# A change to a kernel

A Trainium2 kernel in raw Bass. Each change is traced through the code before it is run; then its result is given, and at the end why.

## The inputs

From the reference program:

~~~python
kernel_name = 'mk_adaln_d2_jaxref_r8_0a7223'
~~~

The reference program's inputs, by name, type and shape:

~~~text
L0_attn_x: float32 [4, 512, 256]
L0_attn_Wq: float32 [256, 256]
L0_attn_Wkv: float32 [32, 256]
L0_attn_Wo: float32 [256, 256]
L0_ffn_router_weight: float32 [64, 256]
L0_ffn_router_bias: float32 [64]
L0_ffn_expert_bias: float32 [64, 256]
L0_c: float32 [4, 256]
L0_wmod: float32 [256, 1536]
L1_attn_Wq: float32 [2048, 256]
L1_attn_Wk: float32 [2048, 256]
L1_attn_Wv: float32 [2048, 256]
L1_attn_Wo: float32 [256, 2048]
L1_attn_gq: float32 [128]
L1_attn_gk: float32 [128]
L1_ffn_lut: float32 [16]
L1_ffn_gate_idx: int32 [688, 256]
L1_ffn_up_idx: int32 [688, 256]
L1_ffn_down_idx: int32 [256, 688]
L1_c: float32 [4, 256]
L1_wmod: float32 [256, 1536]
~~~

## The kernel

This version passes the check below. Parts that the changes do not touch are left out, as marked.

~~~python
from contextlib import ExitStack
import concourse.bass as bass
from concourse import mybir
F32 = mybir.dt.float32
F32R = mybir.dt.float32r
BF16 = mybir.dt.bfloat16
I32 = mybir.dt.int32
ALU = mybir.AluOpType
ACT = mybir.ActivationFunctionType
AX = mybir.AxisListType
P = 128
NB = 4
SEQ = 512
QT = SEQ // P
D = 256
KT = D // P
NH = 16
HD0 = 16
HD1 = 128
HG = 4
NG = NH // HG
ITEMS = HG * QT
ITEMS0 = NH * QT
NE = 64
TOPK = 8
INTER = 688
MT = -(-INTER // P)
LAST = INTER - (MT - 1) * P
LUT = 16
NMOD = 6
SA, CA, GA, SB, CB, GB = range(NMOD)
LATER_MODS = ((0, 1), (0, 2), (1, 0), (1, 1), (1, 2))
NEWTON = 3
NORM_PARTS = 11 + NEWTON
EPS = 1e-5
NEG = -1e30
Q_SLOT = (0, 0, 0, 1, 1, 2)
K_SLOT = (0, 1, 2, 0, 1, 0)
SLOTS = len(Q_SLOT)
SHIFT = SLOTS * HD0
TURN = 23
VALUE = TURN + 2
AFTER = VALUE + 2
VW = 32
LAG1 = 3
SCORE_BANKS = (3, 4, 2)
ORDER = (0, 3, 1, 2)
class Chain:
    def __init__(self, eng, sem):
        self.eng, self.sem, self.base, self.n = eng, sem, 0, 0
    def begin(self, base):
        self.base, self.n = base, 0
    def mark(self, ins):
        self.n += 1
        ins.then_inc(self.sem, 1)
    def wait(self):
        self.eng.wait_ge(self.sem, self.base + self.n)
    def step(self, ins):
        self.mark(ins)
        self.wait()
def rsqrt_seed(dve, ch, y, t, v):
    ch.step(dve.tensor_scalar(t.bitcast(I32), v.bitcast(I32), 1, None, ALU.arith_shift_right))
    ch.mark(dve.tensor_scalar(y.bitcast(I32), t.bitcast(I32), -1.0, float(0x5F3759DF), ALU.mult, ALU.add))
def rsqrt_newton(dve, ch, y, t, v):
    ch.wait()
    ch.step(dve.tensor_tensor(t, y, y, ALU.mult))
    ch.step(dve.scalar_tensor_tensor(out=t, in0=t, scalar=-0.5, in1=v, op0=ALU.mult, op1=ALU.mult))
    ch.mark(dve.scalar_tensor_tensor(out=y, in0=t, scalar=1.5, in1=y, op0=ALU.add, op1=ALU.mult))
def at_step(n, lag, b, new, old):
    if n >= lag:
        return (n - lag, b) if new else (None, None)
    return (n - lag + ITEMS0, b - 1) if old else (None, None)
def f32(ap):
    return ap.bitcast(F32)
def build(nc, a, out):
    x_v = a["x"].rearrange("b (t p) d -> p (b t) d", p=P)
    out_v = out.rearrange("b (t p) d -> p (b t) d", p=P)
    q_parts = nc.dram_tensor("q_parts", (3, D, NB * SEQ), BF16).ap()
    h1_saved = nc.dram_tensor("h1_saved", (NB, P, 2 * KT * SEQ), F32).ap()
    wffn_saved = nc.dram_tensor("wffn_saved", (P, 2 * KT * INTER + MT * D), F32).ap()
    with ExitStack() as top:
        sems = {}
        def sem(name):
            if name not in sems:
                sems[name] = top.enter_context(nc.semaphore(name))
            return sems[name]
        def sb(stack, name, shape, dt=F32):
            return stack.enter_context(nc.sbuf_tensor(name, shape, dt))
        bank = [top.enter_context(nc.psum_tensor(f"bank{i}", [P, 512], F32)) for i in range(8)]
        x = sb(top, "x", [P, NB * QT, D])
        mod1 = sb(top, "mod1", [P, NB, NMOD, D])
        identf = sb(top, "identf", [P, P])
        identb = sb(top, "identb", [P, P], BF16)
        maskb = sb(top, "maskb", [P, P], BF16)
        maskT = sb(top, "maskT", [P, P], BF16)
        pad = sb(top, "pad", [P, 96])
        hN = sb(top, "hN", [P, QT, D])
        hH = sb(top, "hH", [P, KT, SEQ], F32R)
        hL = sb(top, "hL", [P, KT, SEQ], F32R)
        gqk = sb(top, "gqk", [P, 3])
        stats = sb(top, "stats", [P, QT, 6])
        mv = sb(top, "mv", [P, QT, 2])
        sm = sb(top, "sm", [P, 4, 2 * ITEMS])
        negmax = sb(top, "negmax", [P, ITEMS0])
        sums = sb(top, "sums", [P, ITEMS0])
        rsum = sb(top, "rsum", [P, ITEMS0])
        probs = sb(top, "probs", [P, 4, SEQ])
        ytmp = sb(top, "ytmp", [P, 2, D])
        s0 = ExitStack()
        wmod = sb(s0, "wmod", [P, 2, KT, NMOD * D])
        qhi = sb(s0, "qhi", [P, 2, SEQ], BF16)
        qmi = sb(s0, "qmi", [P, 2, SEQ], BF16)
        qlo = sb(s0, "qlo", [P, 2, SEQ], BF16)
        cB = sb(s0, "cB", [P, 2, KT, 1, P])
        qst = sb(s0, "qst", [P, NH * SEQ], BF16)
        mod = [sb(s0, "mod0", [P, NB, NMOD, D]), mod1]
        cT = sb(s0, "cT", [P, 2, KT, NB])
        sc = sb(s0, "sc", [P, 2, KT, NB])
        ones = sb(s0, "ones", [P, P])
        cB0 = sb(s0, "cB0", [P, KT, NB, P])
        W0N = D + P + HD0 + D + NE
        w0 = sb(s0, "w0", [P, KT, W0N])
        w0H = sb(s0, "w0H", [P, KT, W0N], F32R)
        w0L = sb(s0, "w0L", [P, KT, W0N], F32R)
        WQ, WK, WV, WO, WR = (slice(o, o + n) for o, n in
                              ((0, D), (D, P), (D + P, HD0), (D + P + HD0, D), (2 * D + P + HD0, NE)))
        ebias = sb(s0, "ebias", [NE, D])
# ... lines 128 to 130 left out
        nmr = sb(s0, "nmr", [P, HG, QT])
        q32 = probs[:, 0:KT, :]
        sgn = hN[:, 0:2, :]
        kst = sb(s0, "kst", [P, NB * SEQ], BF16)
# ... lines 135 to 181 left out
        def xb(b, t, n=1):
            return x[:, bass.ds(b * QT + t, n), :]
        def modb(l, b, c):
            return mod[l][:, bass.ds(b, 1), c, :]
        def mm3(pe, o, wH, wL, mH, mL, start, stop):
            pe.matmul(o, wL, mH, start=start, stop=False)
            pe.matmul(o, wH, mL, start=False, stop=False)
            return pe.matmul(o, wH, mH, start=False, stop=stop)
        class Norm:
            def __init__(self, name, layer, c, s):
                self.layer, self.c, self.s = layer, c, s
                self.h, self.tp, self.hi, self.lo = (sem(f"{name}_{w}") for w in ("h", "tp", "hi", "lo"))
            def dve(self, dve, ch, b, r):
                for part in range(NORM_PARTS):
                    self.dve_part(part, dve, ch, b, r)
            def dve_part(self, part, dve, ch, b, r, high=hH, low=hL):
# ... lines 198 to 217 left out
                elif part < 6 + NEWTON:
                    ch.wait()
                    for i in range(QT)[half(part - 4 - NEWTON)]:
                        last = dve.tensor_scalar(hN[:, i, :], xb(b, i), mv[:, i, 0:1], sm[:, 2, i:i + 1],
                                                 ALU.subtract, ALU.mult)
                    ch.mark(last)
                elif part < 8 + NEWTON:
                    ch.wait()
                    h = hN[:, half(part - 6 - NEWTON), :]
                    ch.mark(dve.tensor_tensor(h, h, m.to_broadcast([P, QT // 2, D]), ALU.mult))
                elif part < 10 + NEWTON:
                    ch.wait()
# ... lines 230 to 237 left out
            def act(self, act, r, free, high=hH):
                free()
                for k in range(KT):
                    act.wait_ge(self.tp, r * KT + k + 1)
                    act.activation(high[:, k, :], bank[6 + k][:, :], ACT.Copy).then_inc(self.hi, 1)
            def pe(self, pe, r):
                pe.wait_ge(self.h, (r + 1) * 2)
                for k in range(KT):
                    for t in range(QT):
                        last = pe.transpose(bank[6 + k][:, t * P:(t + 1) * P], hN[:, t, k * P:(k + 1) * P],
                                            identf[:, :])
                    last.then_inc(self.tp, 1)
            def wait_ready(self, pe, r):
                pe.wait_ge(self.lo, (r + 1) * KT)
# ... lines 252 to 278 left out
        tr_pe, tr_act = sem("qkT_pe"), sem("qkT_ready")
        s1_pe, max1, exp1, nrm1, t1_pe, ev1, pv1, o1_hi, o1_lo, y1_pe, x1_add = map(
            sem, ("scores1", "max1", "exp1", "normed1", "turned1", "pT1_ready", "pv1", "o1_hi", "o1_lo",
                  "y1_pe", "x1_added"))
        rsum0, y2_gated = sem("rsum0"), sem("y2_gated")
        y1_gated, rsum1 = sem("y1_gated"), sem("rsum1")
        f_loaded, f_zero, f_hi, f_lo = map(sem, ("f_loaded", "f_zero", "f_hi", "f_lo"))
        gu_pe, f_silu, f_h, f_hhi, f_hlo, y2_pe, x2_add, stored = map(
            sem, ("gateup_pe", "silu", "f_h", "f_h_hi", "f_h_lo", "y2_pe", "x2_added", "stored"))
        carriers = [0]
        def vector_carrier(dve):
            dve.memset(pad[:, carriers[0]:carriers[0] + 1], 0.0)
            carriers[0] += 1
        def tensor_carrier(pe, o):
            pe.matmul(o, identb[:, :], identb[:, :], start=True, stop=True)
# ... lines 294 to 317 left out
            def load_q(b, g):
                for s, part in enumerate(Q_SLOT):
                    sp.dma_start(qst[s * HD0:(s + 1) * HD0, g * HG * SEQ:(g + 1) * HG * SEQ].rearrange("d (h t) -> d h t", h=HG),
                                 q_parts[part].rearrange("(h d) t -> d h t", d=HD0)[:, g * HG:(g + 1) * HG, bass.ds(b * SEQ, SEQ)]
                                 ).then_inc(q_loaded[g], 16)
# ... lines 323 to 328 left out
            def load_w1(g):
                sp.dma_start(wg[:, :, :], a["wqkv"][g].rearrange("p (k n) -> p k n", k=3 * KT)).then_inc(w1_loaded, 16)
                sp.dma_start(wo[:, :, :], a["wo1"][g].rearrange("(h p) n -> p h n", p=P)).then_inc(w1_loaded, 16)
            def load_h1(b):
                sp.dma_start(f32(hH[:, :, :]).rearrange("p k t -> p (k t)"), h1_saved[b, :, 0:KT * SEQ]).then_inc(h1_loaded, 16)
                sp.dma_start(f32(hL[:, :, :]).rearrange("p k t -> p (k t)"), h1_saved[b, :, KT * SEQ:]).then_inc(h1_loaded, 16)
# ... lines 335 to 340 left out
            def load_later_h1(g):
                with sp.Fori(1, NB) as b:
                    sp.wait_ge(p1_pe, (g * NB + b) * 3 * QT)
                    load_h1(b)
# ... lines 345 to 357 left out
        def _(pool):
# ... lines 359 to 373 left out
            def link(ins):
                n[0] += 1
                ins.then_inc(gat, 1)
                pool.wait_ge(gat, n[0])
# ... lines 378 to 384 left out
            for i, (src, rows, o, cols, at) in enumerate(jobs):
# ... lines 386 to 395 left out
                for j in range(LUT):
                    link(pool.tensor_scalar(tmp if j else acc, part, float(j), lut[0:rows, j:j + 1],
                                            ALU.is_equal, ALU.mult))
                    if j:
                        link(pool.tensor_tensor(acc, acc, tmp, ALU.add))
# ... lines 401 to 423 left out
        def _(act):
            act.wait_ge(loaded_c, 16)
            act.activation(sc[:, :, :, :], cT[:, :, :, :], ACT.Silu).then_inc(silu_c, 1)
            def copy_mod(u, o, l, b, c):
                act.wait_ge(mod_pe, u + 1)
                for j in range(2):
                    last = act.activation(mod[l][:, b, 2 * c + j, :], o[:, j * D:(j + 1) * D], ACT.Copy,
                                          bias=1.0 if 2 * c + j in (CA, CB) else 0.0)
                last.then_inc(mod_done, 1)
# ... lines 433 to 487 left out
            def split_w1(g):
                act.wait_ge(w1_loaded, (g + 1) * 32)
                act.wait_ge(p1_pe, g * NB * 3 * QT)
                for c in range(3 * KT):
                    act.activation(wgH[:, c, :], wg[:, c, :], ACT.Copy).then_inc(w1_hi, 1)
                act.wait_ge(y1_pe, g * NB * 2)
                for c in range(HG):
                    act.activation(woH[:, c, :], wo[:, c, :], ACT.Copy).then_inc(w1_hi, 1)
            def steps0(b, scores=False, values=False, after=False, end=False):
                for n in range(ITEMS0):
                    for t in range(QT):
                        i, batch = at_step(n, 4 + t, b, scores, values)
                        if i is not None and i % ITEMS == ITEMS - 1:
                            g = i // ITEMS
                            act.wait_ge(nm_pe, batch * NG + g + 1)
                            to = qst[SHIFT:P, g * HG * SEQ:(g + 1) * HG * SEQ].rearrange("p (h t q) -> p h t q", h=HG, t=QT)
                            act.activation(to[:, :, t, :], bank[4][SHIFT:P, :].rearrange("p (h q) -> p h q", h=HG),
                                           ACT.Copy, scale=kmask[SHIFT:P, 4 + t:5 + t]).then_inc(nm_ready, 1)
                    i, batch = at_step(n, TURN, b, scores, values)
                    if i is not None:
                        w = SEQ - i % QT * P
                        act.wait_ge(st_pe, batch * ITEMS0 + i + 1)
                        act.wait_ge(pv0, batch * ITEMS0 + max(i - 3, 0))
                        act.activation(probs[:, i % 4, 0:w], bank[2 + i % 2][:, 0:w], ACT.Exp).then_inc(exp0, 1)
                    i, batch = at_step(n, VALUE, b, scores, values)
                    if i == 0:
                        act.wait_ge(pv0, batch * ITEMS0)
                        act.activation(vS[:, :, 0:HD0], v0[:, bass.ds(batch * QT, QT), :], ACT.Copy).then_inc(v_moved, 1)
                    i, batch = at_step(n, VALUE + 1, b, scores, values)
                    if i is not None and i % ITEMS == ITEMS - 1:
                        act.wait_ge(pv0, batch * ITEMS0 + i + 1)
                        act.wait_ge(o_turned, batch * NG + i // ITEMS)
                        act.activation(oRaw[:, :], bank[5][:, :], ACT.Copy).then_inc(o_copied, 1)
                    i, batch = at_step(n, AFTER, b - 1, after, end)
                    if i is not None:
                        after0(i, batch, isinstance(batch, int) and batch == NB - 1)
# ... lines 524 to 534 left out
            def rounds1(g):
                with act.Fori(0, NB) as b:
# ... lines 537 to 543 left out
                    for u in range(2 * QT):
# ... lines 545 to 547 left out
                        act.activation(dst, bank[u % 3][:, :].rearrange("p (h t) -> p h t", h=HG), ACT.Copy,
                                       scale=1.0 if u % 2 else gqk[:, 2:3]).then_inc(tr_act, 1)
                    for s in range(ITEMS + LAG1 + 2):
                        if s < ITEMS:
                            i = s
                            n = (ORDER[i % QT] + 1) * P
                            act.wait_ge(max1, it * ITEMS + i + 1)
                            act.wait_ge(t1_pe, it * ITEMS + max(i - 3, 0))
                            act.activation(probs[:, i % 4, 0:n], bank[SCORE_BANKS[i % 3]][:, 0:n], ACT.Exp,
                                           bias=negmax[:, i:i + 1], accum_out=sums[:, i:i + 1]).then_inc(exp1, 1)
                        i = s - LAG1
                        if 0 <= i < ITEMS:
                            h, t = i // QT, ORDER[i % QT]
                            act.wait_ge(t1_pe, it * ITEMS + i + 1)
                            act.wait_ge(pv1, it * HG + max(h - 1, 0))
                            at = t * (t + 1) // 2 * P
                            act.activation(pT1[:, h % 2, at:at + (t + 1) * P], bank[5 + i % 2][:, 0:(t + 1) * P],
                                           ACT.Copy).then_inc(ev1, 1)
                        i = s - LAG1 - 2
                        if i >= 0 and i % QT == QT - 1:
                            h = i // QT
# ... lines 569 to 575 left out
            def swiglu(b, following):
                for m in range(MT):
                    act.wait_ge(gu_pe, b * MT + m + 1)
                    act.wait_ge(f_h, b * MT + max(m - 1, 0))
                    act.activation(sg[:, m % 2, :], bank[2 * (m % 2)][:, :], ACT.Silu).then_inc(f_silu, 1)
                    act.wait_ge(f_h, b * MT + m + 1)
                    act.wait_ge(y2_pe, b * 2)
                    act.activation(hmH[:, m, :], hf[:, m % 2, :], ACT.Copy).then_inc(f_hhi, 1)
                if following is not None:
                    norm_f1.act(act, following, lambda: act.wait_ge(gu_pe, following * MT))
# ... lines 586 to 591 left out
        def _(dve):
# ... lines 593 to 595 left out
            for k in range(KT):
                for b in range(NB):
                    last = dve.tensor_scalar(cB0[:, k, b, :], ones[:, :], sc[:, 0, k, b:b + 1], None, ALU.mult)
            last.then_inc(cb_ready, 1)
            norm_ch, ch = chains[1], chains[0]
            def norm_parts(b):
                norm_ch.begin(b * NORM_STEPS)
                for part in range(NORM_PARTS - 1):
                    norm_a0.dve_part(part, dve, norm_ch, b, b)
                assert norm_ch.n == NORM_STEPS, norm_ch.n
            def qkv0(b, following):
# ... lines 607 to 620 left out
                dve.wait_ge(k_hi, b + 1)
                kb, lo = bank[2][:, :], probs[:, 2, :]
                hb, mb = qst[:, 0:SEQ], qst[:, SEQ:2 * SEQ]
                ch.step(dve.tensor_tensor(lo, kb, hb, ALU.subtract))
                ch.step(dve.tensor_copy(mb, lo))
                ch.step(dve.tensor_tensor(lo, lo, mb, ALU.subtract))
                ch.step(dve.tensor_scalar(lo, lo, kmask[:, 2:3], kmask[:, 3:4], ALU.mult, ALU.add))
                ch.step(dve.scalar_tensor_tensor(out=lo, in0=mb, scalar=kmask[:, 1:2], in1=lo, op0=ALU.mult, op1=ALU.add))
                dve.scalar_tensor_tensor(out=kst[:, bass.ds(b * SEQ, SEQ)], in0=hb, scalar=kmask[:, 0:1], in1=lo,
                                         op0=ALU.mult, op1=ALU.add).then_inc(k_read, 1)
                assert ch.n == QK0_STEPS, ch.n
            dve.wait_ge(loaded_x0, 16)
# ... lines 633 to 643 left out
            def after0(n, b, last):
# ... lines 645 to 648 left out
                if n in (0, 2):
# ... lines 650 to 652 left out
                    sign, mag = (w.rearrange("p (one c) d -> p one c d", one=1) for w in (sgn, ytmp[:, :, :]))
                    ch.step(dve.tensor_scalar(sign, g, 0.0, 2.0, ALU.is_ge, ALU.mult))
                    ch.step(dve.scalar_tensor_tensor(out=mag, in0=g, scalar=-1.0, in1=g, op0=ALU.mult, op1=ALU.max))
                    ch.step(dve.tensor_scalar(sign, sign, -1.0, None, ALU.add))
                    ch.step(dve.scalar_tensor_tensor(out=g, in0=mag, scalar=0.25, in1=sign, op0=ALU.max, op1=ALU.mult))
                elif n in (4, 5):
                    k = n - 4
                    dve.wait_ge(ot_hi, b * KT + k + 1)
                    dve.tensor_tensor(oL0[:, k, :], bank[6 + k][:, :], f32(oH0[:, k, :]), ALU.subtract).then_inc(ot_lo, 1)
                elif n in (9, 10):
                    t2 = n - 9
                    dve.wait_ge(y0_pe, b * 2 + t2 + 1)
                    ch.step(dve.tensor_tensor(ytmp[:, :, :], bank[6 + t2][:, :].rearrange("p (t d) -> p t d", d=D),
                                              modb(0, b, GA).to_broadcast([P, 2, D]), ALU.mult))
                    ch.step(dve.tensor_tensor(xb(b, 2 * t2, 2), xb(b, 2 * t2, 2), ytmp[:, :, :], ALU.add))
                elif 11 <= n < 10 + NORM_PARTS:
# ... lines 669 to 690 left out
                elif n == 35:
                    ch.step(dve.tensor_reduce(rsm[:, 3, :], ex[:, :, :], AX.X, ALU.add))
                    ch.step(dve.tensor_tensor(rsm[:, 3, :], rsm[:, 3, :], rsm[:, 2, :], ALU.mult))
                    dve.tensor_tensor(ex[:, :, :], ex[:, :, :], rsm[:, 2, :].rearrange("p (t one) -> p t one", one=1).to_broadcast([P, QT, NE]),
                                      ALU.mult).then_inc(r_w, 1)
                elif n == 41:
                    dve.wait_ge(r_y, b + 1)
                    for t in range(QT):
                        y = bank[6 + t // 2][:, (t % 2) * D:(t % 2 + 1) * D]
                        last = dve.scalar_tensor_tensor(out=hN[:, t, :], in0=hN[:, t, :], scalar=rsm[:, 3, t:t + 1], in1=y,
                                                        op0=ALU.mult, op1=ALU.add)
                    ch.step(last)
                elif n in (42, 43):
                    h = hN[:, 2 * (n - 42):2 * (n - 42) + 2, :]
                    ch.mark(dve.tensor_tensor(h, h, modb(0, b, GB).to_broadcast([P, 2, D]), ALU.mult))
                elif n in (44, 45):
                    ch.wait()
# ... lines 708 to 716 left out
            def split_w1(g, which):
                for c in range(3 * KT + HG)[which]:
                    dve.wait_ge(w1_hi, g * (3 * KT + HG) + c + 1)
                    whole, hi, lo = (w[:, c, :] for w in (wg, wgH, wgL)) if c < 3 * KT else (
                        w[:, c - 3 * KT, :] for w in (wo, woH, woL))
                    dve.tensor_tensor(lo, whole, f32(hi), ALU.subtract).then_inc(w1_lo, 1)
            def steps0(b, scores=False, values=False, after=False, end=False):
                for n in range(ITEMS0):
                    if scores:
                        w = (n % QT + 1) * P
                        dve.wait_ge(s0_pe, b * ITEMS0 + n + 1)
                        dve.tensor_reduce(negmax[:, n:n + 1], bank[n % 2][:, 0:w], AX.X, ALU.max,
                                          negate=True).then_inc(max0, 1)
                    i, batch = at_step(n, 1, b, scores, values)
                    if i is not None and i % ITEMS == ITEMS - 1:
                        g = i // ITEMS
                        nm = negmax[:, g * ITEMS:(g + 1) * ITEMS].rearrange("p (h t) -> p h t", t=QT)
                        hi, mi, lo = (nmp[:, :, SHIFT + j * QT:SHIFT + (j + 1) * QT] for j in range(3))
                        nm_ch.begin((batch * NG + g) * 3)
                        dve.wait_ge(max0, batch * ITEMS0 + i + 1)
                        dve.wait_ge(nm_pe, batch * NG + g)
                        nm_ch.step(dve.tensor_copy(hi, nm))
                        nm_ch.mark(dve.tensor_tensor(nmr[:, :, :], nm, hi, ALU.subtract))
                    i, batch = at_step(n, 2, b, scores, values)
                    if i is not None and i % ITEMS == ITEMS - 1:
                        nm_ch.wait()
                        nm_ch.step(dve.tensor_copy(mi, nmr[:, :, :]))
                        dve.tensor_tensor(lo, nmr[:, :, :], mi, ALU.subtract).then_inc(nm_split, 1)
                    i, batch = at_step(n, VALUE + 2, b, scores, values)
                    if i is not None and i % ITEMS == ITEMS - 1:
                        g = i // ITEMS
                        dve.wait_ge(o_turned, batch * NG + g + 1)
                        pv = bank[4][:, :].rearrange("p (t h d) -> p t h d", t=QT, d=VW)
                        dve.reciprocal(rsum0_t[:, :, :, :], pv[:, :, :, HD0:HD0 + 1]).then_inc(rsum0, 1)
                        dve.wait_ge(rsum0, batch * NG + g + 1)
                        if g == 0:
                            dve.wait_ge(ot_pe, batch * KT)
                        dve.tensor_tensor(
                            oTok[:, :, g * HG * HD0:(g + 1) * HG * HD0].rearrange("p t (h d) -> p t h d", d=HD0),
                            pv[:, :, :, 0:HD0], rsum0_t[:, :, :, :].to_broadcast([P, QT, HG, HD0]),
                            ALU.mult).then_inc(oev0, 1)
                    i, batch = at_step(n, AFTER, b - 1, after, end)
                    if i is not None:
                        if i == ITEMS0 - AFTER:
                            resume.setdefault(i, ch.n)
                            ch.begin(batch * NB0_STEPS)
                            ch.n = resume[i]
                        after0(i, batch, isinstance(batch, int) and batch == NB - 1)
            resume, nm_ch = {}, chains[4]
            steps0(0, scores=True)
            steps0(1, scores=True, values=True, after=True)
            with dve.Fori(2, NB) as b:
                steps0(b, scores=True, values=True, after=True, end=True)
            steps0(NB, values=True, after=True, end=True)
            steps0(NB + 1, end=True)
            ch = chains[3]
            def add_y1(it, b):
                for t2 in range(2):
                    dve.wait_ge(y1_pe, it * 2 + t2 + 1)
                    dve.tensor_tensor(ytmp[:, :, :], bank[5 + t2][:, :].rearrange("p (t d) -> p t d", d=D),
                                      modb(1, b, GA).to_broadcast([P, 2, D]), ALU.mult).then_inc(y1_gated, 1)
                    dve.wait_ge(y1_gated, it * 2 + t2 + 1)
                    dve.tensor_tensor(xb(b, 2 * t2, 2), xb(b, 2 * t2, 2), ytmp[:, :, :], ALU.add).then_inc(x1_add, 1)
                    dve.wait_ge(x1_add, it * 2 + t2 + 1)
            def round1(it, before):
                ch.begin(it * N1_STEPS)
                for u in range(2 * QT):
                    dve.wait_ge(p1_act, it * 3 * QT + u + 1)
                    vector_carrier(dve)
                    for h in range(HG):
                        last = dve.bn_stats(qkst[:, u * HG + h, :], qk[:, u // 2, u % 2, h * HD1:(h + 1) * HD1])
                    last.then_inc(p1_dve, 1)
                dve.wait_ge(p1_dve, (it + 1) * 2 * QT)
                v, w = sm[:, 0, :], sm[:, 2, :]
                me, mo = qkst[:, :, 1], qkst[:, :, 4]
                ch.step(dve.tensor_tensor(v, me, me, ALU.mult))
                ch.step(dve.tensor_tensor(w, mo, mo, ALU.mult))
                ch.step(dve.tensor_tensor(v, v, w, ALU.add))
                ch.step(dve.tensor_tensor(w, qkst[:, :, 2], qkst[:, :, 5], ALU.add))
                ch.step(dve.scalar_tensor_tensor(out=v, in0=w, scalar=2.0 / HD1, in1=v, op0=ALU.mult, op1=ALU.add))
                ch.step(dve.tensor_scalar(v, v, 0.5, EPS, ALU.mult, ALU.add))
                rsqrt_seed(dve, ch, w, sm[:, 1, :], v)
                for _ in range(NEWTON):
                    rsqrt_newton(dve, ch, w, sm[:, 1, :], v)
                ch.wait()
                for u in range(2 * QT):
                    rows = qk[:, u // 2, u % 2, :].rearrange("p (h d) -> p h d", d=HD1)
                    r = sm[:, 2, u * HG:(u + 1) * HG].rearrange("p (h one) -> p h one", one=1)
                    dve.tensor_tensor(rows, rows, r.to_broadcast([P, HG, HD1]), ALU.mult).then_inc(qk_norm, 1)
                if before is not None:
                    add_y1(it - 1, before)
                for s in range(ITEMS + LAG1 + 3):
                    if s < ITEMS:
                        i, n = s, (ORDER[s % QT] + 1) * P
                        dve.wait_ge(s1_pe, it * ITEMS + i + 1)
                        dve.tensor_reduce(negmax[:, i:i + 1], bank[SCORE_BANKS[i % 3]][:, 0:n], AX.X, ALU.max,
                                          negate=True).then_inc(max1, 1)
                    i = s - 1
                    if 0 <= i < ITEMS:
                        dve.wait_ge(exp1, it * ITEMS + i + 1)
                        dve.reciprocal(rsum[:, i:i + 1], sums[:, i:i + 1]).then_inc(rsum1, 1)
                    i = s - 2
                    if 0 <= i < ITEMS:
                        n = (ORDER[i % QT] + 1) * P
                        dve.wait_ge(rsum1, it * ITEMS + i + 1)
                        dve.tensor_scalar(probs[:, i % 4, 0:n], probs[:, i % 4, 0:n], rsum[:, i:i + 1], None,
                                          ALU.mult).then_inc(nrm1, 1)
                    i = s - LAG1 - 3
                    if i >= 0 and i % QT == QT - 1:
                        h = i // QT
                        dve.wait_ge(o1_hi, it * HG + h + 1)
                        dve.tensor_tensor(oL1[:, h, :], bank[7][:, :], f32(oH1[:, h, :]),
                                          ALU.subtract).then_inc(o1_lo, 1)
                assert ch.n == N1_STEPS, ch.n
            def rounds1(g):
                round1(g * NB, None)
                with dve.Fori(1, NB) as b:
                    round1(g * NB + b, b - 1)
            with dve.Fori(0, NG - 1) as g:
                rounds1(g)
                split_w1(g + 1, slice(0, 3 * KT))
                add_y1(g * NB + NB - 1, NB - 1)
                split_w1(g + 1, slice(3 * KT, 3 * KT + HG))
            rounds1(NG - 1)
            add_y1(NG * NB - 1, NB - 1)
            ch = chains[5]
            def swiglu(b, following):
                for m in range(MT):
                    dve.wait_ge(f_silu, b * MT + m + 1)
                    dve.wait_ge(f_hlo, b * MT + max(m - 1, 0))
                    dve.tensor_tensor(hf[:, m % 2, :], bank[2 * (m % 2) + 1][:, :], sg[:, m % 2, :], ALU.mult).then_inc(f_h, 1)
                    if following is not None:
                        if m == 0:
                            ch.begin(following * NORM_STEPS)
                        for part in range(NORM_PARTS - 1)[m * 3:(m + 1) * 3]:
                            norm_f1.dve_part(part, dve, ch, following, following)
                    dve.wait_ge(f_hhi, b * MT + m + 1)
                    dve.tensor_tensor(hmL[:, m, :], hf[:, m % 2, :], f32(hmH[:, m, :]), ALU.subtract).then_inc(f_hlo, 1)
                if following is not None:
                    norm_f1.dve_part(NORM_PARTS - 1, dve, ch, following, following)
                for t2 in range(2):
                    dve.wait_ge(y2_pe, b * 2 + t2 + 1)
                    dve.tensor_tensor(ytmp[:, :, :], bank[4 + t2][:, :].rearrange("p (t d) -> p t d", d=D),
                                      modb(1, b, GB).to_broadcast([P, 2, D]), ALU.mult).then_inc(y2_gated, 1)
                    dve.wait_ge(y2_gated, b * 2 + t2 + 1)
                    dve.tensor_tensor(xb(b, 2 * t2, 2), xb(b, 2 * t2, 2), ytmp[:, :, :], ALU.add).then_inc(x2_add, 1)
                    dve.wait_ge(x2_add, b * 2 + t2 + 1)
            ch.begin(0)
            norm_f1.dve(dve, ch, 0, 0)
            assert ch.n == NORM_STEPS, ch.n
            with dve.Fori(0, NB - 1) as b:
                swiglu(b, b + 1)
            swiglu(NB - 1, None)
        @block.tensor
        def _(pe):
            def modulation(o, c_rows, l, c):
                for k in range(KT):
                    last = pe.matmul(o, c_rows[k], wmod[:, l, k, c * 2 * D:(c + 1) * 2 * D],
                                     start=(k == 0), stop=(k == KT - 1))
                last.then_inc(mod_pe, 1)
            pe.wait_ge(cb_ready, 1)
            pe.wait_ge(loaded_m0, 16)
            for b in range(NB):
                if b >= 2:
                    pe.wait_ge(mod_done, b - 1)
                modulation(bank[4 + b % 2][:, :], [cB0[:, k, b, :] for k in range(KT)], 0, 0)
            norm_a0.pe(pe, 0)
            pe.wait_ge(w0_lo, 1)
            pe.wait_ge(loaded_m, 32)
            def qkv0(b, following):
                norm_a0.wait_ready(pe, b)
                for m in range(KT + 1):
                    if m < KT:
                        pe.wait_ge(q_scaled, b * KT)
                    else:
                        pe.wait_ge(k_read, b)
                    cols = slice(m * P, (m + 1) * P)
                    for k in range(KT):
                        last = mm3(pe, bank[m][:, :], w0H[:, k, cols], w0L[:, k, cols], hH[:, k, :], hL[:, k, :],
                                   k == 0, k == KT - 1)
                    last.then_inc(qkv_pe, 1)
                pe.wait_ge(v_read, b)
                for t in range(QT):
                    rows = slice(t * P, (t + 1) * P)
                    for k in range(KT):
                        last = mm3(pe, bank[3][:, t * HD0:(t + 1) * HD0], hH[:, k, rows], hL[:, k, rows],
                                   w0H[:, k, WV], w0L[:, k, WV], k == 0, k == KT - 1)
                last.then_inc(qkv_pe, 1)
# ... lines 905 to 935 left out
                    norm_f0.wait_ready(pe, b)
                    for t in range(QT):
                        rows = slice(t * P, (t + 1) * P)
                        for k in range(KT):
                            last = mm3(pe, bank[6][:, t * NE:(t + 1) * NE], hH[:, k, rows], hL[:, k, rows],
                                       w0H[:, k, WR], w0L[:, k, WR], k == 0, k == KT - 1)
                    last.then_inc(r_pe, 1)
                elif n == 37:
                    pe.wait_ge(r_w, b + 1)
                    tensor_carrier(pe, bank[7][:, 0:P])
                    for t in range(QT):
                        last = pe.transpose(bank[7][0:NE, t * P:(t + 1) * P], ex[:, t, :], identf[:, :])
                    last.then_inc(r_tp, 1)
                elif n == 39:
                    pe.wait_ge(r_wT, b + 1)
                    for t in range(QT):
                        last = pe.matmul(bank[6 + t // 2][:, (t % 2) * D:(t % 2 + 1) * D], wT[:, t * P:(t + 1) * P], ebias[:, :],
                                         start=True, stop=True)
                    last.then_inc(r_y, 1)
                elif n == 59:
                    norm_a1.pe(pe, b)
            def steps0(b, scores=False, values=False, after=False, end=False):
                for n in range(ITEMS0):
                    if scores:
                        h, t = n // QT, n % QT
                        w = (t + 1) * P
                        if n % ITEMS == 0:
                            pe.wait_ge(q_loaded[n // ITEMS], (b + 1) * SLOTS * 16)
                        pe.wait_ge(max0, b * ITEMS0 + max(n - 1, 0))
                        pe.matmul(bank[n % 2][:, 0:w], qst[0:SHIFT, h * SEQ + t * P:h * SEQ + w],
                                  kst[0:SHIFT, bass.ds(b * SEQ, w)], start=True, stop=False)
                        pe.matmul(bank[n % 2][:, t * P:w], identb[:, :], maskb[:, :], start=False,
                                  stop=True).then_inc(s0_pe, 1)
                    i, batch = at_step(n, 3, b, scores, values)
                    if i is not None and i % ITEMS == ITEMS - 1:
                        g = i // ITEMS
                        pe.wait_ge(nm_split, batch * NG + g + 1)
                        if not isinstance(batch, int) or batch * NG + g > 0:
                            pe.wait_ge(oev0, batch * NG + g - 1)
                        for h in range(HG):
                            last = pe.matmul(bank[4][:, h * P:(h + 1) * P], nmp[:, h, :], identb[:, :], start=True, stop=True)
                        last.then_inc(nm_pe, 1)
                    i, batch = at_step(n, TURN, b, scores, values)
                    if i is not None:
                        h, k = i // QT, i % QT
                        w = SEQ - k * P
                        if i % ITEMS == 0:
                            pe.wait_ge(nm_ready, (batch * NG + i // ITEMS + 1) * QT)
                        pe.wait_ge(exp0, batch * ITEMS0 + max(i - 1, 0))
                        pe.matmul(bank[2 + i % 2][:, 0:w], kst[:, bass.ds(batch * SEQ + k * P, P)],
                                  qst[:, h * SEQ + k * P:(h + 1) * SEQ], start=True, stop=False)
                        pe.matmul(bank[2 + i % 2][:, 0:P], identb[:, :], maskT[:, :], start=False,
                                  stop=True).then_inc(st_pe, 1)
                    i, batch = at_step(n, VALUE, b, scores, values)
                    if i is not None:
                        h, k = i // QT, i % QT
                        rows = slice(h % HG * VW, (h % HG + 1) * VW)
                        if i == 0:
                            pe.wait_ge(v_moved, batch + 1)
                        if i % ITEMS == 0:
                            pe.wait_ge(o_copied, batch * NG + i // ITEMS)
                        pe.wait_ge(exp0, batch * ITEMS0 + i + 1)
                        pe.matmul(bank[5][rows, k * P:], vS[:, k, :], probs[:, i % 4, 0:SEQ - k * P],
                                  start=(k == 0), stop=(k == QT - 1)).then_inc(pv0, 1)
                    i, batch = at_step(n, VALUE + 2, b, scores, values)
                    if i is not None and i % ITEMS == ITEMS - 1:
                        pe.wait_ge(o_copied, batch * NG + i // ITEMS + 1)
                        for t in range(QT):
                            last = pe.transpose(bank[4][:, t * P:(t + 1) * P], oRaw[:, t * P:(t + 1) * P], identf[:, :])
                        last.then_inc(o_turned, 1)
                    i, batch = at_step(n, AFTER, b - 1, after, end)
                    if i is not None:
                        after0(i, batch)
            steps0(0, scores=True)
            steps0(1, scores=True, values=True, after=True)
            with pe.Fori(2, NB) as b:
                steps0(b, scores=True, values=True, after=True, end=True)
            steps0(NB, values=True, after=True, end=True)
            steps0(NB + 1, end=True)
            def out_proj1(it):
                pe.wait_ge(o1_lo, (it + 1) * HG)
                for t in range(QT):
                    rows = slice(t * P, (t + 1) * P)
                    for h in range(HG):
                        last = mm3(pe, bank[5 + t // 2][:, (t % 2) * D:(t % 2 + 1) * D], oH1[:, h, rows], oL1[:, h, rows],
                                   woH[:, h, :], woL[:, h, :], h == 0, h == HG - 1)
                    if t % 2:
                        last.then_inc(y1_pe, 1)
            def round1(g, it, first):
                pe.wait_ge(w1_lo, g * (3 * KT + HG) + (3 * KT if first else 3 * KT + HG))
                pe.wait_ge(h1_loaded, (it + 1) * 32)
                pe.wait_ge(exp1, it * ITEMS)
                for u in range(3 * QT):
                    t, c = (u // 2, u % 2) if u < 2 * QT else (u - 2 * QT, 2)
                    if u >= 3:
                        pe.wait_ge(p1_act, it * 3 * QT + u - 2)
                    else:
                        pe.wait_ge(tr_act, it * 2 * QT)
                    rows = slice(t * P, (t + 1) * P)
                    for k in range(KT):
                        w = c * KT + k
                        last = mm3(pe, bank[u % 3][:, :], hH[:, k, rows], hL[:, k, rows], wgH[:, w, :], wgL[:, w, :],
                                   k == 0, k == KT - 1)
                    last.then_inc(p1_pe, 1)
                if not first:
                    out_proj1(it - 1)
                pe.wait_ge(p1_act, (it + 1) * 3 * QT)
                for u in range(2 * QT):
                    pe.wait_ge(qk_norm, it * 2 * QT + u + 1)
                    if u >= 3:
                        pe.wait_ge(tr_act, it * 2 * QT + u - 2)
                    for h in range(HG):
                        last = pe.transpose(bank[u % 3][:, h * P:(h + 1) * P],
                                            qk[:, u // 2, u % 2, h * HD1:(h + 1) * HD1], identf[:, :])
                    last.then_inc(tr_pe, 1)
                for s in range(ITEMS + LAG1 + 1):
                    if s < ITEMS:
                        i, h, t = s, s // QT, ORDER[s % QT]
                        n = (t + 1) * P
                        if i < QT:
                            pe.wait_ge(tr_act, it * 2 * QT + 2 * (t + 1))
                        pe.wait_ge(exp1, it * ITEMS + max(i - 2, 0))
                        pe.matmul(bank[SCORE_BANKS[i % 3]][:, 0:n], qT[:, h, t * P:n], kT[:, h, 0:n], start=True, stop=False)
                        pe.matmul(bank[SCORE_BANKS[i % 3]][:, t * P:n], identb[:, :], maskb[:, :], start=False,
                                  stop=True).then_inc(s1_pe, 1)
                    i = s - LAG1
                    if 0 <= i < ITEMS:
                        t = ORDER[i % QT]
                        if i == 0:
                            pe.wait_ge(x1_add, it * 2)
                        pe.wait_ge(nrm1, it * ITEMS + i + 1)
                        pe.wait_ge(ev1, it * ITEMS + max(i - 1, 0))
                        for k in range(t + 1):
                            last = pe.transpose(bank[5 + i % 2][:, k * P:(k + 1) * P],
                                                probs[:, i % 4, k * P:(k + 1) * P], identf[:, :])
                        last.then_inc(t1_pe, 1)
                    i = s - LAG1 - 1
                    if 0 <= i and i % QT == QT - 1:
                        h = i // QT
                        pe.wait_ge(ev1, it * ITEMS + i + 1)
                        pe.wait_ge(o1_lo, it * HG + h)
                        for t in range(QT):
                            for k in range(t + 1):
                                at = (t * (t + 1) // 2 + k) * P
                                last = pe.matmul(bank[7][:, t * P:(t + 1) * P], v1[:, k, h * HD1:(h + 1) * HD1],
                                                 pT1[:, h % 2, at:at + P], start=(k == 0), stop=(k == t))
                        last.then_inc(pv1, 1)
            with pe.Fori(0, NG) as g:
                round1(g, g * NB, True)
                with pe.Fori(1, NB) as b:
                    round1(g, g * NB + b, False)
                out_proj1(g * NB + NB - 1)
            def swiglu(b, following):
                norm_f1.wait_ready(pe, b)
                for m in range(MT):
                    pe.wait_ge(f_h, b * MT + max(m - 1, 0))
                    for w in range(2):
                        for k in range(KT):
                            last = mm3(pe, bank[2 * (m % 2) + w][:, :], wguH[:, w, k, m * P:(m + 1) * P],
                                       wguL[:, w, k, m * P:(m + 1) * P], hH[:, k, :], hL[:, k, :], k == 0, k == KT - 1)
                    last.then_inc(gu_pe, 1)
                if following is not None:
                    norm_f1.pe(pe, following)
                pe.wait_ge(f_hlo, (b + 1) * MT)
                pe.wait_ge(x2_add, b * 2)
                for t in range(QT):
                    rows = slice(t * P, (t + 1) * P)
                    for m in range(MT):
                        last = mm3(pe, bank[4 + t // 2][:, (t % 2) * D:(t % 2 + 1) * D], hmH[:, m, rows], hmL[:, m, rows],
                                   wdH[:, m, :], wdL[:, m, :], m == 0, m == MT - 1)
                    if t % 2:
                        last.then_inc(y2_pe, 1)
            pe.wait_ge(f_zero, 2)
            pe.wait_ge(f_lo, 2 * KT + 2)
            norm_f1.pe(pe, 0)
            with pe.Fori(0, NB - 1) as b:
                swiglu(b, b + 1)
            swiglu(NB - 1, None)
RSQRT_STEPS = 2 + 3 * NEWTON
NORM_STEPS = 2 + 2 + RSQRT_STEPS + 2 + 2
QK0_STEPS = KT + 5
NB0_STEPS = 2 * 4 + 4 + NORM_STEPS + 1 + 2 + 4 + 1 + 4 + NORM_STEPS
N1_STEPS = 5 + 1 + RSQRT_STEPS
def kernel(**inputs):
    import numpy as np
    import concourse.bacc as bacc
    from concourse.bass_utils import run_bass_kernel_spmd
    i = {k: np.asarray(v) for k, v in inputs.items()}
    kmask = np.zeros((P, 4 + QT), np.float32)
    kmask[SHIFT:, 3] = 1
    for part in range(3):
        for t in range(QT):
            kmask[SHIFT + part * QT + t, 4 + t] = 1
    for s, part in enumerate(K_SLOT):
        kmask[s * HD0:(s + 1) * HD0, part] = 1
    wk, wv = i["L0_attn_Wkv"][:HD0], i["L0_attn_Wkv"][HD0:]
    wqkv = np.stack([i[f"L1_attn_W{c}"].T for c in "qkv"]).reshape(3, KT, P, NG, HG * HD1)
    arrays = {
        "x": i["L0_attn_x"],
        "cT": np.stack([i[f"L{l}_c"].T for l in range(2)]).reshape(2, KT, P, NB).transpose(2, 0, 1, 3),
        "wmod0": i["L0_wmod"],
        "wmod1": i["L1_wmod"],
        "wq0": i["L0_attn_Wq"].T,
        "wk0": np.tile(wk.T, (1, P // HD0)),
        "wv0": wv.T,
        "wo0": i["L0_attn_Wo"].T,
        "wr": i["L0_ffn_router_weight"].T,
        "ebias": i["L0_ffn_expert_bias"],
        "rbias": i["L0_ffn_router_bias"].reshape(1, NE),
        "kmask": kmask,
        "wqkv": wqkv.transpose(3, 2, 0, 1, 4).reshape(NG, P, 3 * KT * HG * HD1),
        "wo1": i["L1_attn_Wo"].T.reshape(NG, HG * HD1, D),
        "gqk": np.stack([i["L1_attn_gq"], i["L1_attn_gk"]], axis=1),
        "lut": i["L1_ffn_lut"].reshape(1, LUT),
        "idx_gate": i["L1_ffn_gate_idx"].T,
        "idx_up": i["L1_ffn_up_idx"].T,
        "idx_down": i["L1_ffn_down_idx"].T,
    }
    arrays = {k: np.ascontiguousarray(v) for k, v in arrays.items()}
    nc = bacc.Bacc("TRN2", target_bir_lowering=False, num_devices=1)
    aps = {k: nc.dram_tensor(f"in_{k}", v.shape, mybir.dt.from_np(v.dtype), kind="ExternalInput").ap()
           for k, v in arrays.items()}
    out = nc.dram_tensor("out", (NB, SEQ, D), F32, kind="ExternalOutput").ap()
    build(nc, aps, out)
    r = run_bass_kernel_spmd(nc, [{f"in_{k}": v for k, v in arrays.items()}], core_ids=[0])
    return r.results[0]["out"]
~~~

## The check

Each version is built for the chip and then run in the instruction-level simulator with its race detector on. The run must end, and the outputs must be finite and agree with the reference within bounds. A version can fail by a data race, a semaphore race, a deadlock, NaN or inf, wrong values, a read of memory that it has not written, or a refusal by the build. The simulator fills memory that was never written with NaN and refuses most reads of bytes that still belong to an earlier tile.

## Change 1, to the kernel above

~~~diff
--- before.py
+++ after.py
@@ -39,7 +39,7 @@
 SLOTS = len(Q_SLOT)
 SHIFT = SLOTS * HD0
 TURN = 23
-VALUE = TURN + 2
+VALUE = TURN + 3
 AFTER = VALUE + 2
 VW = 32
 LAG1 = 3
~~~

### Trace

1. The diff has one hunk: `VALUE = TURN + 2` becomes `VALUE = TURN + 3`, so VALUE goes 25 to 26 and `AFTER = VALUE + 2` goes 27 to 28. Affected are the lags of the value matmuls (`pv0`, bank 5, `probs`, `vS`), the `oRaw` copy (`o_copied`), the turn back (`o_turned`, bank 4), `oev0`, and `after0`. TURN, and so `st_pe` and `exp0`, keeps lag 23.

2. Which items run where? The call is `at_step(n, lag, b, scores, values)`, so `new` is scores and `old` is values. In `steps0(0, scores=True)` the transposed scores run items 0 to 40 at n = 23 to 63. In `steps0(1, ...)` they run batch 0 items 41 to 63 at n = 0 to 22, then batch 1 items from n = 23. With lag 26, values run batch 0 items 0 to 37 in pass 0, then 38 to 63 at n = 0 to 25 of pass 1.

3. Is a probs slot reused too early? Exp of item i writes `probs[:, i % 4]` after `act.wait_ge(pv0, batch * ITEMS0 + max(i - 3, 0))`. For i = 4 that is pv0 ≥ 1: value of item 0 has finished with slot 0. The wait names the item count and not the lag, so the four slots stay guarded.

4. Does the steady loop still move? Middle trip, batch 0, n = 40: PE issues scores item 17 after exp0 ≥ 16 (items to 15), then value item 14 after exp0 ≥ 15. ACT's exp 17 needs st_pe ≥ 18 and pv0 ≥ 14, which is value item 13, issued at n = 39. Within a batch the cycle is open.

5. Group edge: value item 16 at n = 42 waits `o_copied` ≥ 1. ACT copies group 0 at lag 27, item 15, n = 42, after exp 19, which needs pv0 ≥ 16 (value 15 at n = 41) and st_pe ≥ 20 (issued before the value in PE's n = 42). It is reached. Group 0's turn is at n = 43 on PE, with its `oev0` consumer on DVE at n = 43; `nm` of group 2 at n = 50 waits oev0 ≥ 1. Bank 4 keeps its order: `nm_ready` of group 1 is awaited by PE at n = 39, before the turn at 43.

6. The batch edge. The wait has `max(i - 3, 0)`, so batch 1 items 0 to 3 all wait pv0 ≥ 64, the whole of batch 0. Does PE issue value item 63 before it needs any of those exps?
   PE, pass 1, n = 23: scores (1,0) need exp0 ≥ 64; value 61.
   n = 24: scores (1,1) need exp0 ≥ 64 + max(0,0) = 64; value 62, pv0 becomes 63.
   n = 25: scores (1,2) come first in the code and run `pe.wait_ge(exp0, batch * ITEMS0 + max(i - 1, 0))` = 65. Value 63 stands after it in the same step.

7. ACT at n = 23 of pass 1: exp (1,0) has st_pe ≥ 65 met, then waits pv0 ≥ 64. Only 63 can come, since value 63 sits behind PE's wait for exp0 ≥ 65, and the 65th exp0 increment is this very exp. Each waits on the other.

8. Could anything else free them? `exp0` is incremented only by the printed Exp activation and `pv0` only by the printed value matmul. The semaphore waits stand in each engine's own stream, and nothing printed moves value 63 ahead of the wait. With VALUE = 25, value 63 fell at n = 24, ahead of scores (1,2) at n = 25, so the old code had exactly one step of margin.

9. Does anything fail sooner? `vS` for batch 0 is copied at n = 26 before `v_moved`, which PE awaits. `after0` starts in pass 1 at n = 28, after the stall. On DVE, `resume` is keyed by `ITEMS0 - AFTER`, now 36, and `after=True` in pass 1 reaches item 35, so the key is first met at n = 0 of the next pass with a matching count. The bodies of `after0` are partly left out and are not needed. No shape, bank or allocation changes, so the build has nothing printed to refuse.

10. Weighing: slots, bank 4 and bank 5 stay guarded; the circular wait of steps 6 and 7 is met on every schedule at the start of batch 1's turned scores. Forecast: a hang, with PE at exp0 ≥ 65 and ACT at pv0 ≥ 64.

Verdict before the run: it deadlocks (chance of passing: 3 in 100).

### Result

The version deadlocked.

~~~text
DeadlockException: Deadlock detected!
simulate(): machine quiescent with 31 timeline(s) still parked — deadlock:
  core 0 I-1130: parked on SemWait { wait: SyncWait { sync_type: semaphore, id: 157, ant_name: Some("pv0"), wait_mode: sem_ge_imm, wait_value: Some(64), wait_reg: None }, receive_overhead_ns: 8 }
  core 0 I-3106: parked on SemWait { wait: SyncWait { sync_type: semaphore, id: 150, ant_name: Some("scores0"), wait_mode: sem_ge_imm, wait_value: Some(91), wait_reg: None }, receive_overhead_ns: 7 }
  core 0 I-656: parked on SemWait { wait: SyncWait { sync_type: semaphore, id: 174, ant_name: Some("h1_stored"), wait_mode: sem_ge_imm, wait_value: Some(128), wait_reg: None }, receive_overhead_ns: 8 }
[cut]
~~~

## Trying a fix

Steps 6 and 7 found it: the message's `pv0` 64 is ACT's clipped wait; `scores0` 91 is DVE, starved at n = 26. A repair must ask only for the previous user of each probs slot across the batch edge: 61, 62, 63. Other printed clips close no ring.

~~~diff
--- before.py
+++ after.py
@@ -508,5 +508,5 @@
                         w = SEQ - i % QT * P
                         act.wait_ge(st_pe, batch * ITEMS0 + i + 1)
-                        act.wait_ge(pv0, batch * ITEMS0 + max(i - 3, 0))
+                        act.wait_ge(pv0, batch * ITEMS0 + i - 3 if not isinstance(batch, int) or batch > 0 else max(i - 3, 0))
                         act.activation(probs[:, i % 4, 0:w], bank[2 + i % 2][:, 0:w], ACT.Exp).then_inc(exp0, 1)
                     i, batch = at_step(n, VALUE, b, scores, values)
~~~

Exp (1,0) now needs `pv0` 61, given at n = 22, so PE gets `exp0` 65 at n = 25 and issues value 63, before ACT copies `vS` at n = 26. Slot 0 was last read by item 60, which the count covers. Batch 0 keeps its clip, and a loop's batch is at least 2, so no count is negative. The remaining risk is the left-out `after0` work, now cut between passes at item 36; it looks small. Chance of passing: 87 in 100.

The patched version passed the check.

The run confirms that the cycle is gone and that no fault hid behind it in the simulator; the patched version was not run on a chip. It cures the fault, keeps VALUE at `TURN + 3` and gives up no overlap. "A repair must ask only" is too strong: issuing value 63 earlier also serves. "a loop's batch is at least 2" is false: `b - 1` gives 1, still never a negative count.

## Why change 1 failed

A wait that protects a ring of slots needs to count no further than the slot's previous user. The clip in `max(i - 3, 0)` is exact for batch 0, where items 0 to 2 have no earlier item in their slots. In a later batch it makes items 0 to 2 wait for the whole previous batch, which is safe for the slots but more than they need. With that wait, VALUE may exceed TURN by at most 2, the old distance. A chip would hang too (not run): by the Trainium skill's TensorE page MATMULs stay in program order and only LDWEIGHTS is pulled ahead.

The trace in hindsight. The forecast of a hang was right, and steps 6 and 7 decided it. Recounting gives the same numbers in both, among them value 62 at n = 24 leaving `pv0` at 63. The printed part of the message shows ACT's side of the cycle; PE's wait for `exp0` 65 follows from the code and from the 90 increments of `scores0` after which DVE waits for 91.

Step 8's claims that `exp0` is incremented "only by the printed Exp activation" and `pv0` "only by the printed value matmul" could not be checked against the left-out lines; no printed line contradicts them. Step 9's "matching count" for DVE rests on `after0`, which is partly left out. The failing run stopped before that point; the patched version, with the same AFTER, ran past it and passed.

To carry over. When a pipeline lag between stages is changed, trace the batch boundary, where a `max(i - k, 0)` wait requires the whole previous batch, and check that the last old item is issued before the first wait that depends on the new batch.
